# A change to a kernel

A Trainium2 kernel in raw Bass. Each change is traced through the code before it is run; then its result is given, and at the end why.

## The inputs

From the reference program:

~~~python
kernel_name = 'mk_conv_preact_d2_conv_nhwc192_r2_d35baf'
~~~

The reference program's inputs, by name, type and shape:

~~~text
x: float32 [2, 128, 128, 96]
L0_conv_w_qkv: float32 [1, 1, 96, 288]
L0_conv_b_qkv: float32 [288]
L0_conv_w_dw: float32 [3, 3, 1, 288]
L0_conv_b_dw: float32 [288]
L0_conv_temperature: float32 [1, 4, 1, 1]
L0_conv_w_out: float32 [1, 1, 96, 96]
L0_conv_b_out: float32 [96]
~~~

## The kernel

This version passes the check below. Parts that the changes do not touch are left out, as marked.

~~~python
from contextlib import ExitStack
import concourse.bass as bass
from concourse import mybir
ALU = mybir.AluOpType
ACT = mybir.ActivationFunctionType
X = mybir.AxisListType.X
F32 = mybir.dt.float32
F16 = mybir.dt.float16
BF16 = mybir.dt.bfloat16
I32 = mybir.dt.int32
U32 = mybir.dt.uint32
P = 128
B, H, W, C = 2, 128, 128, 96
HEADS = 4
HC = C // HEADS
CV = C + 1
GN = 32
GC = C // GN
TAPS = [(dy, dx) for dy in range(3) for dx in range(3)]
WSCALE = 1024.0
# ... lines 21 to 23 left out
KK = 9
MR = MC * KK
HM, WM = W - 2, C - 2
# ... lines 27 to 29 left out
PADW = W + 2
XCR = C + 6
QROWS = 32
# ... lines 33 to 35 left out
HH = C // 2
SLOTS = 12
SLOT = 8 * PADW
V_TERMS = ((0, 2, ALU.subtract), (1, 2, ALU.add), (2, 1, ALU.subtract), (3, 1, ALU.subtract))
# ... lines 40 to 43 left out
class Count:
    def __init__(self, eng, sem):
        self.eng, self.sem, self.n = eng, sem, 0
    def done(self, ins):
# ... lines 48 to 50 left out
    def then_wait(self, ins):
        self.eng.wait_ge(self.sem, self.done(ins))
def chunk_stats(nc, img, row, stats, q, groups):
    for g in groups:
        last = nc.vector.bn_stats(stats[:, g, bass.ds(q, 1), :].rearrange("p a s -> p (a s)"),
                                  img[:, bass.ds(row, QROWS), GC * g:GC * g + GC])
# ... lines 57 to 90 left out
STACKS, STACKS_C = 4, 9
def stack_weights(eng, hi, lo, wa, wb, wc, sem, sem_c):
    def move(dst, src, sem):
        eng.dma_start(dst, src).then_inc(sem, 16)
    by_dx = lambda t, lines, dx: t[lines].rearrange("p (a b) o -> p a b o", b=3)[:, :, dx, :]
    move(wa[0:C], hi[0:C], sem)
    move(wa[C:P], hi[0:32], sem)
    move(wb[0:C], lo[0:C], sem)
    move(wb[C:P], hi[32:64], sem)
    for dx in range(3):
        move(wc[32 * dx:32 * dx + 32], by_dx(hi, slice(64, C), dx), sem_c)
        move(wc[C + dx:C + dx + 1], by_dx(hi, slice(C, CV), dx), sem_c)
        move(wc[C + 3 + dx:C + 4 + dx], by_dx(lo, slice(C, CV), dx), sem_c)
def prepare(nc, k, ins, x, img):
    with ExitStack() as ctx:
        sb = lambda n, s, d: ctx.enter_context(nc.sbuf_tensor(n, s, d))
        sem = lambda n: ctx.enter_context(nc.semaphore(n))
        w_aug = sb("w_aug", [CV, 3 * C], F32)
# ... lines 109 to 114 stand in the diff
        wqk_lo = sb("wqk_lo", [CV, 12, 2 * C], F16)
        ones_row = sb("ones_row", [1, SLOT + 2], F16)
# ... lines 117 to 128 stand in the diff
            sp.dma_start(w_aug[0:C, :], ins["w_qkv"].rearrange("a b c o -> (a b c) o")).then_inc(weights_in, 16)
            sp.dma_start(w_aug[C:CV, :], ins["b_qkv"].rearrange("(a o) -> a o", a=1)).then_inc(weights_in, 16)
            w_dw = ins["w_dw"].rearrange("a b c o -> c (a b o)")
            sp.dma_start(dw_all[0:C].rearrange("p t o -> p (t o)"), w_dw.to_broadcast([C, KK * 3 * C])
                         ).then_inc(weights_in, 16)
# ... lines 134 to 140 stand in the diff
                             .to_broadcast([HC, 1])).then_inc(weights_in, 16)
            for q in range(NQ):
                sp.dma_start(img[:, QROWS * q:QROWS * (q + 1), :], x[0][:, QROWS * q:QROWS * (q + 1), :]
                             ).then_inc(x_in[q], 16)
            sp.wait_ge(lined, 2)
# ... lines 146 to 154 left out
        def _(pool):
# ... lines 156 to 184 left out
            nc.gpsimd.affine_select(k["same_block"][:, :], k["same_block"][:, :], [[MC, KK], [0, MC]],
                                    ALU.is_ge, 0.0, base=MC - 1, channel_multiplier=-1).then_inc(pooled, 1)
            nc.gpsimd.memset(k["edge"][0:C, :], 0.0)
            nc.gpsimd.memset(ones_row[:, :], 0.0)
# ... lines 189 to 195 stand in the diff
            dve.wait_ge(pooled, 1)
            nc.vector.tensor_scalar(k["minus_ident"][:, :], k["ident"][:, :], -1.0, None, ALU.mult)
            nc.vector.tensor_copy(k["ident16"][:, :], k["ident"][:, :])
# ... lines 199 to 224 left out
            for h in range(2):
                for a in range(2):
                    at, of = slice(C * h + HH * a, C * h + HH * a + HH), slice(C * a + HH * h, C * a + HH * h + HH)
# ... lines 228 to 233 left out
            centre = w_full[C:CV, 4, 0:2 * C].rearrange("p (h a c) -> p h a c", h=2, a=2)
# ... lines 235 to 243 left out
            dve.sem_inc(made, 1)
            dve.wait_ge(rounded, 1)
            nc.vector.scalar_tensor_tensor(wqk_lo[:, 0:3], g(0), WSCALE, wqk_hi[:, 0:3], ALU.mult, ALU.subtract)
            nc.vector.scalar_tensor_tensor(wqk_lo[:, 9:12], g(2), WSCALE, wqk_hi[:, 9:12], ALU.mult, ALU.subtract)
            dve.wait_ge(rounded, 2)
# ... lines 249 to 258 stand in the diff
            c.then_wait(last)
        @block.scalar
        def _(act):
            act.wait_ge(made, 1)
# ... lines 263 to 265 left out
            act.wait_ge(made, 2)
            nc.scalar.activation(wqk_hi[:, 3:9], w_mid[:].rearrange("p i t o -> p (i t) o"), ACT.Copy,
                                 scale=0.5 * WSCALE).then_inc(rounded, 1)
        @block.tensor
# ... lines 270 to 289 stand in the diff
    CHUNKS = (3, 2, 0, 1)
    slot_out = [ORDER[n % SLOTS] % SLOTS for n in range(UNITS)]
    C2 = 2 * C
    with ExitStack() as ctx:
        sb = lambda n, s, d: ctx.enter_context(nc.sbuf_tensor(f"{n}{b}", s, d))
        psum = lambda n, s: ctx.enter_context(nc.psum_tensor(f"{n}{b}", s, F32))
        xa = sb("xa", [P, SLOTS, 8, PADW], F16)
# ... lines 297 to 303 stand in the diff
        mom_c = sb("mom_c", [1, 2, C], F32)
        mom_t = sb("mom_t", [C, 2], F32)
        side = sb("side", [P, 2, 2, C2], F32)
        td = sb("td", [P, 2, 2, C2], F32)
        y = sb("y_s", [P, 2, 2, C2], F32)
        qk = sb("qk", [P, 4, 2, 2 * C2], F16)
        gram = sb("gram", [C, 2, C2], F32)
        g_sum = sb("g_sum", [C, 2, C], F32)
        diag = sb("diag", [C, 2, C], F32)
# ... lines 313 to 324 stand in the diff
        wfa, wfb = sb("wfa", [P, 12, C], F16), sb("wfb", [P, 12, C], F16)
        wfc = sb("wfc", [XCR, 4, C], F16)
        ps = [psum(f"ps_a{j}_", [P, 2, 512]) for j in range(2)]
# ... lines 328 to 338 stand in the diff
        flat = lambda t, u: in_slot(t, u % SLOTS)
        dram = lambda t, u: t[:, SLOT * u:SLOT * u + SLOT]
# ... lines 341 to 346 stand in the diff
        def _(sp):
            def load_rows(u):
                if b == 0:
                    return
                if u >= 2:
                    sp.wait_ge(turned, u)
                sp.dma_start(img[:, rows_of(u), :], x[b][:, rows_of(u), :]).then_inc(rows_ready[u % 2], 16)
            def spread(u):
# ... lines 355 to 367 stand in the diff
                u, slot, done = AGAIN[m], slot_out[m], parts_in[(UNITS + m) % 3]
                sp.wait_ge(outs, m + 1)
                sp.wait_ge(done, reloads_seen(m))
                for t, d, n in ((xa, v_dram[0], P), (xb, v_dram[1], P), (xc, v_dram[2], C)):
                    sp.dma_start(in_slot(t, slot)[0:n], dram(d, u)).then_inc(done, 16)
            for u in range(4):
                load_rows(u)
# ... lines 375 to 393 stand in the diff
                rows = slice(QROWS * q, QROWS * q + QROWS)
                sp.dma_start(x1_dram[:, QROWS * C * q:QROWS * C * (q + 1)],
                             img[:, rows, :].rearrange("p a c -> p (a c)")).then_inc(x1_out, 16)
# ... lines 397 to 400 left out
            for j in range(len(AGAIN) // 8, NQ):
                store(j)
# ... lines 403 to 438 stand in the diff
                if n >= 2:
                    pool.wait_ge(evac, n - 1)
                nc.gpsimd.tensor_tensor(td[:, n % 2, :, 0:C], m(0), m(1), ALU.add)
                nc.gpsimd.tensor_tensor(td[:, n % 2, :, C:C2], m(0), m(1), ALU.subtract).then_inc(o_t, 1)
        @block.vector
        def _(dve):
            c = Count(dve, dve_own)
            group_stats(nc, dve, c, k["stats"], k["dev"], part, ps_s, mom, stat_ready, stat_summed, stat_rooted)
            c.then_wait(nc.vector.tensor_copy(mom_c[0:1].rearrange("p m (g j) -> p m g j", j=GC),
# ... lines 448 to 481 stand in the diff
                nc.vector.tensor_tensor(td[:, s, 1], side[:, s, 0], side[:, s, 1], ALU.subtract).then_inc(d_made, 1)
                dve.wait_ge(d_made, n + 1)
                dve.wait_ge(t_made, n + 1)
# ... lines 485 to 487 left out
                nc.vector.tensor_tensor(y[:, s], ps[s][:, 0, 0:2 * C2].rearrange("p (r o) -> p r o", r=2), td[:, s],
                                        ALU.add).then_inc(y_made, 1)
            def qk_low(n):
                dve.wait_ge(qk_hi, n + 1)
                if n >= 4:
# ... lines 493 to 515 stand in the diff
            half = lambda t, h: t[0:C, 0, C * h:C * h + C]
            both = lambda t: t[0:C, 0, 0:C2].rearrange("p (h o) -> p h o", h=2)
            c.then_wait(nc.vector.tensor_tensor(g_sum[:], gram[:, :, 0:C], gram[:, :, C:C2], ALU.add))
            c.then_wait(nc.vector.tensor_tensor(g_sum[:], both(ps[0]), g_sum[:], ALU.add))
            c.then_wait(nc.vector.tensor_tensor(diag[:], g_sum[:], k["ident"][0:C, 0:C].unsqueeze(1)
                                                .to_broadcast([C, 2, C]), ALU.mult))
# ... lines 522 to 526 left out
            nc.vector.tensor_tensor(small[:, 0, :], inv[0:HH, 2, :], k["temp"][:, :], ALU.mult)
# ... lines 528 to 536 left out
            c.then_wait(nc.vector.tensor_reduce(small[:, 1, :], sc[:], X, ALU.max))
            c.then_wait(nc.vector.tensor_scalar(small[:, 2, :], small[:, 1, :], -1.0, None, ALU.mult))
# ... lines 539 to 559 stand in the diff
                nc.vector.scalar_tensor_tensor(rows, ps[n % 2][:, 0, 0:2 * C2].rearrange("p (j r) -> p j r", j=2), 1.0 / WSCALE, rows, ALU.mult, ALU.add
                                               ).then_inc(o_a, 1)
            def inner_rows(n):
                dve.wait_ge(o_a, n + 1)
                dve.wait_ge(o_t, n + 1)
                rows = img[:, 4 * ORDER[n]:4 * ORDER[n] + 4, :].rearrange("p (j r) c -> p j (r c)", j=2)
# ... lines 566 to 577 left out
            for j, i in ((NQ - 2, PER - 1),) + tuple((NQ - 1, i) for i in range(PER)):
                q = CHUNKS[j]
                dve.wait_ge(evac, (j + 1) * PER)
                last = chunk_stats(nc, img, q * QROWS, k["stats"], q, range(GN // PER * i, GN // PER * (i + 1)))
            c.then_wait(last)
        @block.scalar
# ... lines 584 to 597 stand in the diff
                    act.wait_ge(t_made, n - 1)
                    act.wait_ge(d_made, n - 1)
                nc.scalar.activation(side[:, n % 2], ps[n % 2][:, 1, 0:2 * C2].rearrange("p (r o) -> p r o", r=2),
                                     ACT.Copy).then_inc(s_made, 1)
            def qk_high(n):
                act.wait_ge(y_made, n + 1)
                if n >= 4:
# ... lines 605 to 618 stand in the diff
                                 ).then_inc(gram_out, 1)
            act.wait_ge(att, 1)
# ... lines 621 to 642 stand in the diff
                    act.wait_ge(o_t, n - 1)
                nc.scalar.activation(side[:, n % 2, :, 0:C2], ps[n % 2][:, 1, 0:2 * C2].rearrange("p (j r) -> p j r", j=2), ACT.Copy, scale=1.0 / WSCALE
                                     ).then_inc(o_s, 1)
        @block.tensor
        def _(pe):
# ... lines 648 to 650 left out
            def turn(u):
                rows_in(u)
                if u >= 2:
                    pe.wait_ge(normed, u)
                elif u == 1:
                    pe.wait_ge(normed, 1)
                for r in range(3 if u == UNITS - 1 else 4):
                    last = nc.tensor.transpose(ps_w[0:C, u % 2, r * W:r * W + W], img[:, 4 * u + 1 + r, :],
                                               k["ident"][:, :])
                last.then_inc(turned, 1)
# ... lines 661 to 690 left out
            nc.tensor.transpose(ps_w[0:C, 1, 0:W], img[:, 0, :], k["ident"][:, :]).then_inc(turned, 1)
            turn(0)
            group_stats_sums(nc, pe, k, part, ps_s, stat_ready, stat_summed)
            pe.wait_ge(mom_row, 1)
            for j in range(2):
                last = nc.tensor.matmul(ps[0][0:C, 0, j:j + 1], mom_c[0:1, j, :], k["ident"][0:1, 0:1], start=True,
                                        stop=True)
# ... lines 698 to 713 stand in the diff
                grams(n)
            nc.tensor.matmul(ps_g[0:C, 0:2 * C2], k["zeros"][:, 0:C], k["zeros"][:, 0:2 * C2], start=False,
# ... lines 716 to 718 left out
                last = nc.tensor.transpose(ps[0][0:C, 0, C * h:C * h + C], gram[:, h, C:C2], k["ident"][0:C, 0:C])
            last.then_inc(att_pe, 1)
            pe.wait_ge(att, 2)
            for h in range(2):
                last = nc.tensor.transpose(ps[1][0:C, 0, C * h:C * h + C], g_sum[:, h, :], k["ident"][0:C, 0:C])
# ... lines 724 to 747 stand in the diff
                last = nc.tensor.matmul(ps[0][:, j, 0:4 * C], k["zeros"][:, 0:P], k["zeros"][:, 0:4 * C], start=False,
                                        stop=True, skip_group_check=True)
            last.then_inc(outs, 1)
            for n in range(1, UNITS):
# ... lines 752 to 763 left out
def motif_grams(nc, b, k, img, x_after, f_dram, x1_out, att_sems, sems):
    CHUNK = 24
    COLS = CHUNK + 2
    PIECE = 12
    PIECES = C // PIECE
    UNITS = C // 2
# ... lines 770 to 772 left out
    XP = W + 2
    TCOLS = MG * COLS * CK
    LAG = 2
    with ExitStack() as ctx:
        sb = lambda n, s, d: ctx.enter_context(nc.sbuf_tensor(f"{n}{b}", s, d))
        split = [sb(f"split{s}_", [P, 2, XP, PIECE], F16) for s in range(2)]
# ... lines 779 to 809 left out
        def places(u):
            q = min(u // PER_CHUNK, C // CHUNK - 1)
            at = [(q, 2 * u - CHUNK * q)]
# ... lines 813 to 815 left out
        def _(sp):
# ... lines 817 to 827 left out
            for q in range(NQ):
                rows = slice(QROWS * q, QROWS * q + QROWS)
# ... lines 830 to 841 left out
        def _(act):
            group_stats_root(nc, act, k, sums(), mom, summed, rooted)
            def high(j):
                act.wait_ge(normed, j + 1)
                if j >= 2:
                    act.wait_ge(turn_lo, PER_PIECE * (j - 1))
                nc.scalar.activation(half(j, 0), piece(j), ACT.Copy).then_inc(hi_done, 1)
# ... lines 849 to 873 left out
        def _(pe):
# ... lines 875 to 878 left out
            def turn(u):
                if u == 0:
                    pe.wait_ge(cleared, 4)
                if u % PER_PIECE == 0:
                    pe.wait_ge(hi_done, u // PER_PIECE + 1)
                    pe.wait_ge(lo_done, u // PER_PIECE + 1)
                for h, ps, out_, done in ((0, ps_hi, out_hi, turn_hi), (1, ps_lo, out_lo, turn_lo)):
                    if u >= 2:
                        pe.wait_ge(out_, u - 1)
                    for j in range(6):
                        c_, ki = 2 * u + j // 3, j % 3
                        last = nc.tensor.transpose(ps[u % 2][:].bitcast(F16)[:, P * j:P * j + P],
                                                   split[(u // PER_PIECE) % 2][:, h, ki:ki + W, c_ % PIECE],
                                                   k["ident16"][:, :])
                    last.then_inc(done, 1)
# ... lines 894 to 896 left out
            def gram(m, groups=range(MG)):
                q = min(m // 8, 3)
                s, at = q % 2, 3 * m - CHUNK * q
# ... lines 900 to 952 left out
            nc.tensor.matmul(ps_a[0][0:MR, 0:MG * MC], k["ident"][0:MR, 0:MR],
                             k["own_big"][:].rearrange("p g d -> p (g d)"), start=True, stop=False)
# ... lines 955 to 958 left out
            nc.tensor.transpose(ps_a[1][0:MG, 0:MR], mn[:, :], k["ident"][0:MR, 0:MR]).then_inc(post_pe, 1)
# ... lines 960 to 964 left out
        def _(dve):
            c = Count(dve, own)
            group_stats(nc, dve, c, k["stats"], k["dev"], part, sums(), mom, ready, summed, rooted)
            def norm(j):
                for g in range(PIECE // GC * j, PIECE // GC * (j + 1)):
                    fg = img[:, :, GC * g:GC * g + GC]
                    last = nc.vector.tensor_scalar(fg, fg, mom[:, 0, g:g + 1], mom[:, 1, g:g + 1], ALU.subtract,
                                                   ALU.mult)
                last.then_inc(normed, 1)
# ... lines 974 to 1051 left out
def motif_terms(nc, b, k, x, f_dram, x1_dram, out, gram_sems):
    R = SLAB
    N = SLABS
    SLOTS = 4
# ... lines 1056 to 1058 left out
    with ExitStack() as ctx:
        sb = lambda n, s, d: ctx.enter_context(nc.sbuf_tensor(f"{n}{b}", s, d))
        sem = lambda n: ctx.enter_context(nc.semaphore(f"{n}{b}"))
# ... lines 1062 to 1070 left out
        scale = sb("scale", [P, KK], F32)
# ... lines 1072 to 1079 left out
        moved = [sem(f"moved{s}_") for s in range(2)]
# ... lines 1081 to 1083 left out
        after = {i: number[(i, KK - 1)] + 1 for i in range(N)}
        last_row = lambda i: min(R * i + R - 1, HM - 1)
# ... lines 1086 to 1110 left out
        def _(sp):
            def load_rows(dst, src, i, sem_):
                sp.dma_start(dst[:, i % SLOTS, :], src[:, R * i * C:(R * i + R) * C]).then_inc(sem_[i % SLOTS], 16)
# ... lines 1114 to 1171 left out
        def _(dve):
# ... lines 1173 to 1198 left out
            def own_patches(i):
# ... lines 1200 to 1205 left out
                rows = [(slice(top, end), 3.0)]
# ... lines 1207 to 1229 left out
        def _(act):
            act.wait_ge(scaled, 1)
            for n, (i, sh) in enumerate(steps):
# ... lines 1233 to 1235 left out
                nc.scalar.activation(rnd_m[:, n % 2], prod[:, n % PRODS], ACT.Identity,
                                     bias=k["plus_round"][:, 0:1], scale=scale[:, sh:sh + 1]).then_inc(rm_done, 1)
# ... lines 1238 to 1240 left out
                nc.scalar.activation(rnd[:, n % RNDS], rnd_m[:, n % 2], ACT.Identity,
                                     bias=k["minus_round"][:, 0:1]).then_inc(rnd_done, 1)
        @block.tensor
        def _(pe):
            for n, (i, sh) in enumerate(steps):
                dx = TAPS[sh][1]
# ... lines 1247 to 1256 left out
                    nc.tensor.matmul(o(m), k["ident"][:, :], rnd[:, n % RNDS, BR * m:BR * m + BR, :], start=False,
                                     stop=False, skip_group_check=True)
# ... lines 1259 to 1263 left out
def build(nc, x, w_qkv, b_qkv, w_dw, b_dw, temperature, w_out, b_out, out):
# ... lines 1265 to 1268 left out
    ins = dict(w_qkv=w_qkv, b_qkv=b_qkv, w_dw=w_dw, b_dw=b_dw, temperature=temperature, w_out=w_out, b_out=b_out)
    with ExitStack() as ctx:
        sb = lambda n, s, d: ctx.enter_context(nc.sbuf_tensor(n, s, d))
        k = dict(
            ident=sb("ident", [P, P], F32), minus_ident=sb("minus_ident", [P, P], BF16),
# ... lines 1274 to 1276 left out
            own_block=sb("own_block", [P, 2, KK], F32), pick=sb("pick", [P, 2, 3], F32),
            same_head=sb("same_head", [C, C], F32), same_block=sb("same_block", [MR, MR], F32),
            order3=sb("order3", [CW, 3, MR], F32), ident16=sb("ident16", [P, P], F16), own=sb("own8", [MR, MC], F32), iota=sb("iota", [P, 32], F32),
# ... lines 1280 to 1290 stand in the diff
        att_sems = {n: ctx.enter_context(nc.semaphore(n)) for n in ATT_SEMS}
        for b in range(B):
            with nc.sbuf_tensor(f"img{b}", [P, H, C], F32) as img:
# ... lines 1294 to 1315 left out
~~~

## The check

Each version is built for the chip and then run in the instruction-level simulator with its race detector on. The run must end, and the outputs must be finite and agree with the reference within bounds. A version can fail by a data race, a semaphore race, a deadlock, NaN or inf, wrong values, a read of memory that it has not written, or a refusal by the build. The simulator fills memory that was never written with NaN and refuses most reads of bytes that still belong to an earlier tile.

## Change 1, to the kernel above

~~~diff
--- before.py
+++ after.py
@@ -109,6 +109,8 @@
         dw_all = sb("dw_all", [CV, KK, 3 * C], F32)
         b_dw = sb("b_dw_row", [CV, 3 * C], F32)
         w_full = sb("w_full", [CV, KK, 3 * C], F32)
+        wv_t = sb("wv_t", [C, KK, CV], F32)
+        wv_sum = sb("wv_sum", [C, 3, CV], F32)
         w_sum = sb("w_sum", [CV, 3, 2 * C], F32)
         w_mid = sb("w_mid", [CV, 2, 3, 2 * C], F32)
         wqk_hi = sb("wqk_hi", [CV, 12, 2 * C], F16)
@@ -117,12 +119,12 @@
         edge_row = sb("edge_row", [1, PADW], F16)
         plane_i = sb("plane_i", [P, 1], I32)
         iota_i = sb("iota_i", [P, 32], I32)
-        ps_wv = ctx.enter_context(nc.psum_tensor("ps_wv", [HH, 4, 512], F32))
+        ps_wv = ctx.enter_context(nc.psum_tensor("ps_wv", [C, 2, 512], F32))
         weights_in = sem("weights_in")
         x_in = [sem(f"x_in{q}") for q in range(NQ)]
-        zeroed, pooled, made, rounded, turned, dve_own, split, stacked, stacked_c, lined, moved = (
+        zeroed, pooled, made, rounded, turned, dve_own, split, stacked, stacked_c, lined, moved, wv_out = (
             sem(n) for n in ("pre_zeroed", "pre_pooled", "pre_made", "pre_rounded", "pre_turned", "pre_dve",
-                             "pre_split", "pre_stacked", "pre_stacked_c", "pre_lined", "pre_moved"))
+                             "pre_split", "pre_stacked", "pre_stacked_c", "pre_lined", "pre_moved", "pre_wv"))
         block = ctx.enter_context(nc.Block())
         @block.sync
         def _(sp):
@@ -134,7 +136,7 @@
             sp.dma_start(dw_all[C:CV].rearrange("p t o -> p (t o)"), w_dw).then_inc(weights_in, 16)
             sp.dma_start(b_dw[C:CV, :], ins["b_dw"].rearrange("(a o) -> a o", a=1)).then_inc(weights_in, 16)
             sp.dma_start(k["w_out"][:], ins["w_out"].rearrange("a b (h c) o -> (a b c) h o", h=2)).then_inc(weights_in, 16)
-            sp.dma_start(k["b_out"][C:CV, :], ins["b_out"].rearrange("(a o) -> a o", a=1)).then_inc(weights_in, 16)
+            sp.dma_start(k["b_out"][:, :], ins["b_out"].rearrange("(a o) -> a o", a=1)).then_inc(weights_in, 16)
             for h in range(HEADS):
                 sp.dma_start(k["temp"][HC * (h % 2):HC * (h % 2) + HC, h // 2:h // 2 + 1],
                              ins["temperature"].rearrange("a h b c -> (a b c) h")[:, h:h + 1]
@@ -189,7 +191,18 @@
             nc.gpsimd.memset(edge_row[:, :], 0.0).then_inc(lined, 1)
             pool.wait_ge(lined, 1)
             nc.gpsimd.memset(ones_row[:, 0:SLOT].rearrange("p (j i x) -> p j i x", j=2, i=4)[:, :, 1, 1:W + 1], 2.0)
+            nc.gpsimd.memset(k["last_row"][:], 0.0)
             nc.gpsimd.memset(edge_row[:, 1:W + 1], -1.0).then_inc(lined, 1)
+            pool.wait_ge(lined, 2)
+            nc.gpsimd.memset(k["last_row"][:, 0, C:CV], 1.0)
+            nc.gpsimd.memset(k["last_row"][:, 1, C:CV], -1.0).then_inc(lined, 1)
+            pool.wait_ge(wv_out, 1)
+            nc.gpsimd.tensor_tensor(wv_sum[:], wv_t[:, 0:3, :], wv_t[:, 6:9, :], ALU.add).then_inc(lined, 1)
+            nc.gpsimd.tensor_copy(k["wv_u"][:, 0:3, :], wv_t[:, 0:3, :])
+            nc.gpsimd.tensor_copy(k["wv_u"][:, 9:12, :], wv_t[:, 6:9, :])
+            pool.wait_ge(lined, 4)
+            nc.gpsimd.tensor_tensor(k["wv_u"][:, 3:6, :], wv_sum[:], wv_t[:, 3:6, :], ALU.add)
+            nc.gpsimd.tensor_tensor(k["wv_u"][:, 6:9, :], wv_sum[:], wv_t[:, 3:6, :], ALU.subtract)
         @block.vector
         def _(dve):
             c = Count(dve, dve_own)
@@ -249,10 +262,11 @@
             nc.vector.scalar_tensor_tensor(wqk_lo[:, 3:9], w_mid[:].rearrange("p i t o -> p (i t) o"), 0.5 * WSCALE,
                                            wqk_hi[:, 3:9], ALU.mult, ALU.subtract).then_inc(split, 1)
             dve.wait_ge(turned, 1)
-            for j in range(4):
-                n = min(5, 2 * KK - 5 * j)
-                nc.vector.tensor_copy(k["wv_t"][:].rearrange("p h t c -> p (h t) c")[:, 5 * j:5 * j + n, :],
-                                      ps_wv[:, j, 0:n * CV].rearrange("p (t c) -> p t c", c=CV))
+            for j in range(2):
+                n = min(5, KK - 5 * j)
+                last = nc.vector.tensor_copy(wv_t[:, 5 * j:5 * j + n, :],
+                                             ps_wv[:, j, 0:n * CV].rearrange("p (t c) -> p t c", c=CV))
+            last.then_inc(wv_out, 1)
             for q in range(NQ):
                 dve.wait_ge(x_in[q], 16)
                 last = chunk_stats(nc, img, QROWS * q, k["stats"], q, range(GN))
@@ -270,20 +284,20 @@
         def _(pe):
             pe.wait_ge(pooled, 1)
             pe.wait_ge(made, 1)
-            for j in range(2 * KK):
-                at = 2 * C + HH * (j // KK)
+            for j in range(KK):
                 last = nc.tensor.transpose(ps_wv[:, j // 5, (j % 5) * CV:(j % 5) * CV + CV],
-                                           w_full[:, j % KK, at:at + HH], k["ident"][0:CV, 0:CV])
+                                           w_full[:, j, 2 * C:3 * C], k["ident"][0:CV, 0:CV])
             last.then_inc(turned, 1)
-ATT_SEMS = ("stat_ready", "stat_summed", "stat_rooted", "a_dve", "padded", "ones_in", "turned", "normed", "v0_made",
-            "v_made", "hi_done", "lo_done", "mom_row", "mom_col", "conv_done", "s_made", "t_made", "d_made", "y_made",
+ATT_SEMS = ("stat_ready", "stat_summed", "stat_rooted", "a_dve", "padded", "ones_in", "turned", "normed", "v_made", "hi_done", "lo_done", "mom_row", "mom_col", "conv_done", "s_made", "t_made", "d_made", "y_made",
             "qk_hi", "qk_lo", "gram_done", "gram_out", "att", "att_pe", "att_act", "wf_split", "wf_in", "wfc_in",
             "outs", "o_s", "o_t", "o_a", "evac") \
-    + ("rows_ready0", "rows_ready1", "parts_in0", "parts_in1", "parts_in2", "saved0", "saved1", "saved2")
+    + ("rows_ready0", "rows_ready1", "parts_in0", "parts_in1", "parts_in2", "saved0", "saved1", "saved2",
+       "dup_in0", "dup_in1", "dup_in2", "wfl_in", "wfo_in")
 def attention(nc, b, k, x, img, v_dram, x1_dram, x1_out, sems):
     UNITS = H // 4
     PAIRS = H // 2
-    MOVES = 6
+    MOVES = 5
+    AHEAD = 3
     RELOADS = 3
     AGAIN = list(range(16, UNITS - SLOTS)) + list(range(16))
     ORDER = list(range(24, UNITS)) + list(range(UNITS - SLOTS, 24)) + AGAIN
@@ -297,7 +311,7 @@
         xb = sb("xb", [P, SLOTS, 8, PADW], F16)
         xc = sb("xc", [XCR, SLOTS, 8, PADW], F16)
         z = sb("z", [C, 18, W], F32)
-        vt = sb("vt", [CV, 2, 8, W], F32)
+        vt = sb("vt", [C, 2, 8, W], F32)
         low = sb("low", [C, 3, 8, PADW], F16)
         part = sb("part", [P, 4, GN], F32)
         mom = sb("mom", [P, 2, GN], F32)
@@ -313,12 +327,8 @@
         inv = sb("inv", [C, 3, 2], F32)
         sc = sb("sc", [HH, 2, HH], F32)
         small = sb("small", [HH, 5, 2], F32)
-        probs = sb("probs", [HH, 2, HH], F32)
-        mix = sb("mix", [HH, 2, C], F32)
-        cells = vt[:].rearrange("p s i x -> p (s i x)")
-        wf = cells[:, 0:KK * C].rearrange("p (t o) -> p t o", o=C)
-        wf_sum = cells[:, KK * C:12 * C].rearrange("p (t o) -> p t o", o=C)
-        wf_mid = cells[:, 12 * C:18 * C].rearrange("p (t o) -> p t o", o=C)
+        probs = sb("probs", [HH, 2, C], F32)
+        mix = sb("mix", [C, C], F32)
         cells16 = qk[0:CV].rearrange("p s r o -> p (s r o)")
         wf_hi, wf_lo = (cells16[:, 12 * C * j:12 * C * j + 12 * C].rearrange("p (t o) -> p t o", o=C)
                         for j in range(2))
@@ -328,11 +338,13 @@
         ps_g = psum("ps_g", [P, 512])
         ps_s = psum("ps_s", [P, 2, GN])
         ps_w = psum("ps_w", [P, 2, 512])
-        (stat_ready, stat_summed, stat_rooted, dve_own, padded, ones_in, turned, normed, v0_made, v_made, hi_done,
+        (stat_ready, stat_summed, stat_rooted, dve_own, padded, ones_in, turned, normed, v_made, hi_done,
          lo_done, mom_row, mom_col, conv_done, s_made, t_made, d_made, y_made, qk_hi, qk_lo, gram_done, gram_out, att,
-         att_pe, att_act, wf_split, wf_in, wfc_in, outs, o_s, o_t, o_a, evac) = (sems[n] for n in ATT_SEMS[:34])
+         att_pe, att_act, wf_split, wf_in, wfc_in, outs, o_s, o_t, o_a, evac) = (sems[n] for n in ATT_SEMS[:33])
         rows_ready = [sems[f"rows_ready{j}"] for j in range(2)]
         parts_in = [sems[f"parts_in{j}"] for j in range(3)]
+        dup_in = [sems[f"dup_in{j}"] for j in range(3)]
+        wfl_in, wfo_in = sems["wfl_in"], sems["wfo_in"]
         saved = [sems[f"saved{j}"] for j in range(3)]
         spreads = [len(range(j, UNITS, 3)) for j in range(3)]
         in_slot = lambda t, s: t[:, s].rearrange("p i x -> p (i x)")
@@ -341,6 +353,10 @@
         def reloads_seen(m):
             r = (UNITS + m) % 3
             return 16 * MOVES * spreads[r] + 16 * RELOADS * (len(range(r, UNITS + m, 3)) - spreads[r])
+        WF_SCALE = (WSCALE, 0.5 * WSCALE, 0.5 * WSCALE, WSCALE)
+        wf_bank = lambda i: (ps_w[:, i, :] if i < 2 else ps[1][:, i - 2, :])
+        wf_at = lambda i: wf_bank(i)[0:CV, 0:3 * C].rearrange("p (t o) -> p t o", o=C)
+        by_dx = lambda t, lines, dx: t[lines].rearrange("p (a b) o -> p a b o", b=3)[:, :, dx, :]
         rows_of = lambda u: slice(0 if u == 0 else 4 * u + 1, min(4 * u + 5, H))
         block = ctx.enter_context(nc.Block())
         @block.sync
@@ -355,13 +371,13 @@
                 sp.wait_ge(lo_done, u + 1)
                 lo = lambda c, d: low[32 * c:32 * c + 32, u % 3].rearrange("p i x -> p (i x)")[:, d:SLOT]
                 done = parts_in[u % 3]
-                sp.dma_start(flat(xb, u)[0:C], flat(xa, u)[0:C]).then_inc(done, 16)
                 sp.dma_start(flat(xa, u)[C:P], lo(0, 0)).then_inc(done, 16)
                 sp.dma_start(flat(xb, u)[C:P], lo(1, 0)).then_inc(done, 16)
                 for dx in range(3):
                     sp.dma_start(flat(xc, u)[32 * dx:32 * dx + 32, 0:SLOT - dx], lo(2, dx)).then_inc(done, 16)
             def save(u):
                 sp.wait_ge(parts_in[u % 3], 16 * MOVES * (u // 3 + 1))
+                sp.wait_ge(dup_in[u % 3], 16 * (u // 3 + 1))
                 for t, d, n in ((xa, v_dram[0], P), (xb, v_dram[1], P), (xc, v_dram[2], C)):
                     sp.dma_start(dram(d, u), flat(t, u)[0:n]).then_inc(saved[u // 8], 16)
             def reload(m):
@@ -375,19 +391,22 @@
             sp.dma_start(xc[C:XCR].rearrange("p s i x -> p s (i x)"),
                          k["ones_v"][:, :].unsqueeze(1).to_broadcast([6, SLOTS, SLOT])).then_inc(ones_in, 16)
             sp.wait_ge(padded, 1)
-            load_rows(4)
-            spread(0)
-            load_rows(5)
-            spread(1)
+            for u in range(AHEAD):
+                load_rows(4 + u)
+                spread(u)
             for u in range(UNITS):
-                if u + 6 < UNITS:
-                    load_rows(u + 6)
-                if u + 2 < UNITS:
-                    spread(u + 2)
+                if u + 4 + AHEAD < UNITS:
+                    load_rows(u + 4 + AHEAD)
+                if u + AHEAD < UNITS:
+                    spread(u + AHEAD)
                 if u < UNITS - SLOTS:
                     save(u)
-            sp.wait_ge(wf_split, 1)
-            stack_weights(sp, wf_hi, wf_lo, wfa, wfb, wfc, wf_in, wfc_in)
+            sp.wait_ge(att_act, 7)
+            sp.dma_start(wfa[0:C], wf_hi[0:C]).then_inc(wf_in, 16)
+            sp.dma_start(wfa[C:P], wf_hi[0:32]).then_inc(wf_in, 16)
+            sp.dma_start(wfb[C:P], wf_hi[32:64]).then_inc(wf_in, 16)
+            for dx in range(3):
+                sp.dma_start(wfc[32 * dx:32 * dx + 32], by_dx(wf_hi, slice(64, C), dx)).then_inc(wfc_in, 16)
             def store(j):
                 q = CHUNKS[j]
                 sp.wait_ge(evac, (j + 1) * (QROWS // 4))
@@ -403,36 +422,20 @@
         @block.gpsimd
         def _(pool):
             nc.gpsimd.memset(z[:, 0, :], 0.0)
+            nc.gpsimd.memset(probs[:], 0.0)
             nc.gpsimd.memset(xc[0:C, :, 7, W:PADW], 0.0)
             for col in (0, W + 1):
                 nc.gpsimd.memset(xa[0:C, :, :, col:col + 1], 0.0)
                 last = nc.gpsimd.memset(low[:, :, :, col:col + 1], 0.0)
             last.then_inc(padded, 1)
-            def v_terms(u, which):
-                at, out = 4 * (u % 4), vt[0:C, u % 2].rearrange("p (j i) x -> p i j x", i=4)
-                row = lambda d: z[:, at + d:at + d + 3:2, :]
-                if 0 in which:
-                    pool.wait_ge(normed, u + 2)
-                    if u >= 2:
-                        pool.wait_ge(lo_done, u - 1)
-                for i, (p_, q_, op) in enumerate(V_TERMS):
-                    if i in which:
-                        last = nc.gpsimd.tensor_tensor(out[:, i], row(p_), row(q_), op)
-                if 3 in which:
-                    last.then_inc(v_made, 1)
             def even_sum(n):
                 pool.wait_ge(s_made, n + 1)
                 if n >= 2:
                     pool.wait_ge(y_made, n - 1)
                 nc.gpsimd.tensor_tensor(td[:, n % 2, 0], side[:, n % 2, 0], side[:, n % 2, 1], ALU.add
                                         ).then_inc(t_made, 1)
-            pool.wait_ge(padded, 1)
-            v_terms(1, range(4))
-            v_terms(2, range(4))
             for n in range(PAIRS):
                 even_sum(n)
-                if n // 2 + 3 < UNITS:
-                    v_terms(n // 2 + 3, (0, 1) if n % 2 == 0 else (2, 3))
             for n in range(UNITS):
                 m = lambda j: side[:, n % 2, :, j * C:j * C + C]
                 pool.wait_ge(o_s, n + 1)
@@ -448,34 +451,32 @@
                                               mom[0:1].unsqueeze(3).to_broadcast([1, 2, GN, GC])))
             dve.sem_inc(mom_row, 1)
             dve.wait_ge(mom_col, 1)
-            c.then_wait(nc.vector.tensor_copy(mom_t[:, :], ps[0][0:C, 0, 0:2]))
+            nc.vector.tensor_scalar(mom_t[:, 0:1], ps[0][0:C, 0, 0:1], -1.0, None, ALU.mult)
+            c.then_wait(nc.vector.tensor_copy(mom_t[:, 1:2], ps[0][0:C, 0, 1:2]))
+            dve.sem_inc(mom_col, 1)
             dve.wait_ge(padded, 1)
-            def scaled(rows, src):
-                return nc.vector.tensor_scalar(z[:, rows, :].rearrange("p r x -> p (r x)"), src, mom_t[:, 0:1],
-                                               mom_t[:, 1:2], ALU.subtract, ALU.mult)
-            def norm(u):
-                dve.wait_ge(turned, u + 2)
-                if u >= 4:
-                    dve.wait_ge(v_made, u - 3)
-                s, at = u % 2, 4 * (u % 4) + 2
-                n = 3 if u == UNITS - 1 else 4
-                if n == 3:
-                    nc.vector.memset(z[:, at + 3, :], 0.0)
-                if u % 4 == 3 and n == 4:
-                    scaled(slice(0, 2), ps_w[0:C, s, 2 * W:4 * W])
-                scaled(slice(at, at + n), ps_w[0:C, s, 0:n * W]).then_inc(normed, 1)
-            def first_terms():
-                dve.wait_ge(normed, 2)
-                out = vt[0:C, 0].rearrange("p (j i) x -> p i j x", i=4)
+            def v_terms(u, which=range(4)):
+                at, out = 4 * (u % 4), vt[:, u % 2].rearrange("p (j i) x -> p i j x", i=4)
+                row = lambda d: z[:, at + d:at + d + 3:2, :]
+                if 0 in which:
+                    if u == UNITS - 1:
+                        nc.vector.memset(z[:, at + 5, :], 0.0).then_inc(padded, 1)
+                        dve.wait_ge(padded, 2)
+                    dve.wait_ge(normed, u + 2)
+                    if u >= 2:
+                        dve.wait_ge(hi_done, u - 1)
                 for i, (p_, q_, op) in enumerate(V_TERMS):
-                    last = nc.vector.tensor_tensor(out[:, i], z[:, p_:p_ + 3:2, :], z[:, q_:q_ + 3:2, :], op)
-                last.then_inc(v0_made, 1)
+                    if i in which:
+                        last = nc.vector.tensor_tensor(out[:, i], row(p_), row(q_), op)
+                if 3 in which:
+                    last.then_inc(v_made, 1)
             def low_part(u):
                 dve.wait_ge(hi_done, u + 1)
                 if u >= 3:
                     dve.wait_ge(parts_in[u % 3], 16 * MOVES * (u // 3))
-                nc.vector.tensor_tensor(low[:, u % 3, :, 1:W + 1], vt[0:C, u % 2], xa[0:C, u % SLOTS, :, 1:W + 1],
-                                        ALU.subtract).then_inc(lo_done, 1)
+                nc.vector.scalar_tensor_tensor(low[:, u % 3, :, 1:W + 1], vt[:, u % 2], mom_t[:, 1:2],
+                                               xa[0:C, u % SLOTS, :, 1:W + 1], ALU.mult, ALU.subtract
+                                               ).then_inc(lo_done, 1)
             def rows_out(n):
                 s = n % 2
                 dve.wait_ge(s_made, n + 1)
@@ -493,23 +494,22 @@
                     dve.wait_ge(gram_done, n - 3)
                 nc.vector.tensor_tensor(qk[:, n % 4, :, C2:2 * C2], y[:, n % 2], qk[:, n % 4, :, 0:C2], ALU.subtract
                                         ).then_inc(qk_lo, 1)
-            dve.wait_ge(turned, 1)
-            scaled(slice(1, 2), ps_w[0:C, 1, 0:W]).then_inc(normed, 1)
-            norm(0)
-            first_terms()
-            norm(1)
-            low_part(0)
-            norm(2)
-            low_part(1)
-            norm(3)
+            v_terms(0)
+            v_terms(1)
+            for u in range(AHEAD):
+                low_part(u)
+                if u + 2 < AHEAD + 1:
+                    v_terms(u + 2)
             for u in range(UNITS):
                 rows_out(2 * u)
-                if u + 4 < UNITS:
-                    norm(u + 4)
+                if u + 1 + AHEAD < UNITS:
+                    v_terms(u + 1 + AHEAD, (0, 1))
                 qk_low(2 * u)
                 rows_out(2 * u + 1)
-                if u + 2 < UNITS:
-                    low_part(u + 2)
+                if u + AHEAD < UNITS:
+                    low_part(u + AHEAD)
+                if u + 1 + AHEAD < UNITS:
+                    v_terms(u + 1 + AHEAD, (2, 3))
                 qk_low(2 * u + 1)
             dve.wait_ge(gram_out, 1)
             dve.wait_ge(att_pe, 1)
@@ -539,21 +539,16 @@
             dve.sem_inc(att, 1)
             dve.wait_ge(att_act, 2)
             c.then_wait(nc.vector.reciprocal(small[:, 4, :], small[:, 3, :]))
-            c.then_wait(nc.vector.tensor_tensor(probs[:], probs[:], small[:, 4, :].unsqueeze(2)
-                                                .to_broadcast([HH, 2, HH]), ALU.mult))
+            for h in range(2):
+                of = slice(HH * h, HH * h + HH)
+                last = nc.vector.tensor_scalar(probs[:, h, of], probs[:, h, of], small[:, 4, h:h + 1], None, ALU.mult)
+            c.then_wait(last)
             dve.sem_inc(att, 1)
-            dve.wait_ge(att_act, 4)
-            c.then_wait(nc.vector.tensor_tensor(wf[C:CV, 4, :], wf[C:CV, 4, :], k["b_out"][C:CV, :], ALU.add))
-            c.then_wait(nc.vector.tensor_tensor(wf_sum[:, :], wf[:, 0:3, :], wf[:, 6:9, :], ALU.add))
-            nc.vector.tensor_tensor(wf_mid[:, 0:3], wf_sum[:, :], wf[:, 3:6, :], ALU.add)
-            c.then_wait(nc.vector.tensor_tensor(wf_mid[:, 3:6], wf_sum[:, :], wf[:, 3:6, :], ALU.subtract))
-            dve.sem_inc(att, 1)
-            dve.wait_ge(att_act, 5)
-            nc.vector.scalar_tensor_tensor(wf_lo[:, 0:3], wf[:, 0:3], WSCALE, wf_hi[:, 0:3], ALU.mult, ALU.subtract)
-            nc.vector.scalar_tensor_tensor(wf_lo[:, 9:12], wf[:, 6:9], WSCALE, wf_hi[:, 9:12], ALU.mult, ALU.subtract)
-            dve.wait_ge(att_act, 6)
-            nc.vector.scalar_tensor_tensor(wf_lo[:, 3:9], wf_mid[:, :], 0.5 * WSCALE,
-                                           wf_hi[:, 3:9], ALU.mult, ALU.subtract).then_inc(wf_split, 1)
+            for i in range(4):
+                dve.wait_ge(att_act, 4 + i)
+                nc.vector.scalar_tensor_tensor(wf_lo[:, 3 * i:3 * i + 3, :], wf_at(i), WF_SCALE[i],
+                                               wf_hi[:, 3 * i:3 * i + 3, :], ALU.mult, ALU.subtract
+                                               ).then_inc(wf_split, 1)
             def outer_rows(n):
                 dve.wait_ge(outs, n + 1)
                 rows = img[:, 4 * ORDER[n]:4 * ORDER[n] + 4, :].rearrange("p (j r) c -> p j (r c)", j=2)
@@ -584,14 +579,27 @@
         def _(act):
             group_stats_root(nc, act, k, ps_s, mom, stat_summed, stat_rooted)
             def high(u):
-                if u == 0:
-                    act.wait_ge(v0_made, 1)
-                else:
-                    act.wait_ge(v_made, u)
+                act.wait_ge(v_made, u + 1)
                 if u >= SLOTS:
                     act.wait_ge(conv_done, 2 * (u - SLOTS) + 2)
                     act.wait_ge(saved[(u - SLOTS) // 8], 16 * 3 * min(8, UNITS - SLOTS - (u - SLOTS) // 8 * 8))
-                nc.scalar.activation(xa[0:C, u % SLOTS, :, 1:W + 1], vt[0:C, u % 2], ACT.Copy).then_inc(hi_done, 1)
+                nc.scalar.activation(xa[0:C, u % SLOTS, :, 1:W + 1], vt[:, u % 2], ACT.Identity, scale=mom_t[:, 1:2]
+                                     ).then_inc(hi_done, 1)
+            def duplicate(u):
+                act.wait_ge(hi_done, u + 1)
+                act.dma_start(flat(xb, u)[0:C], flat(xa, u)[0:C]).then_inc(dup_in[u % 3], 16)
+            def centred(rows, src):
+                return nc.scalar.activation(z[:, rows, :].rearrange("p r x -> p (r x)"), src, ACT.Identity,
+                                            bias=mom_t[:, 0:1])
+            def norm(u):
+                act.wait_ge(turned, u + 2)
+                if u >= 3:
+                    act.wait_ge(v_made, u - 2)
+                s, at = u % 2, 4 * (u % 4) + 2
+                n = 3 if u == UNITS - 1 else 4
+                if u % 4 == 3 and n == 4:
+                    centred(slice(0, 2), ps_w[0:C, s, 2 * W:4 * W])
+                centred(slice(at, at + n), ps_w[0:C, s, 0:n * W]).then_inc(normed, 1)
             def inner(n):
                 act.wait_ge(conv_done, n + 1)
                 if n >= 2:
@@ -605,14 +613,26 @@
                     act.wait_ge(gram_done, n - 3)
                 nc.scalar.activation(qk[:, n % 4, :, 0:C2], y[:, n % 2], ACT.Copy).then_inc(qk_hi, 1)
             act.wait_ge(padded, 1)
-            high(0)
-            high(1)
+            act.wait_ge(mom_col, 2)
+            act.wait_ge(turned, 1)
+            centred(slice(1, 2), ps_w[0:C, 1, 0:W]).then_inc(normed, 1)
+            for u in range(3):
+                norm(u)
+            for u in range(AHEAD):
+                high(u)
+                duplicate(u)
+                if u + 3 < AHEAD + 2:
+                    norm(u + 3)
             for u in range(UNITS):
                 inner(2 * u)
-                if u + 2 < UNITS:
-                    high(u + 2)
+                if u + AHEAD < UNITS:
+                    high(u + AHEAD)
                 qk_high(2 * u)
+                if u + AHEAD < UNITS:
+                    duplicate(u + AHEAD)
                 inner(2 * u + 1)
+                if u + AHEAD + 2 < UNITS:
+                    norm(u + AHEAD + 2)
                 qk_high(2 * u + 1)
             act.wait_ge(gram_done, PAIRS + 1)
             nc.scalar.activation(gram[:], ps_g[0:C, 0:2 * C2].rearrange("p (h o) -> p h o", h=2), ACT.Copy
@@ -621,22 +641,20 @@
             nc.scalar.activation(inv[:, 1, :], inv[:, 0, :], ACT.Sqrt).then_inc(att_act, 1)
             act.wait_ge(att, 3)
             for h in range(2):
-                last = nc.scalar.activation(probs[:, h, :], sc[:, h, :], ACT.Exp, bias=small[:, 2, h:h + 1],
-                                            accum_out=small[:, 3, h:h + 1])
+                last = nc.scalar.activation(probs[:, h, HH * h:HH * h + HH], sc[:, h, :], ACT.Exp,
+                                            bias=small[:, 2, h:h + 1], accum_out=small[:, 3, h:h + 1])
             last.then_inc(att_act, 1)
             act.wait_ge(att_pe, 3)
-            nc.scalar.activation(mix[:], ps[0][0:HH, 1, 0:C2].rearrange("p (h o) -> p h o", h=2), ACT.Copy
-                                 ).then_inc(att_act, 1)
-            act.wait_ge(att_pe, 4)
-            nc.scalar.activation(wf[:, 0:5, :], ps_w[0:CV, 0, 0:5 * C].rearrange("p (t o) -> p t o", o=C), ACT.Copy)
-            nc.scalar.activation(wf[:, 5:9, :], ps_w[0:CV, 1, 0:4 * C].rearrange("p (t o) -> p t o", o=C),
-                                 ACT.Copy).then_inc(att_act, 1)
-            act.wait_ge(att_act, 4)
-            nc.scalar.activation(wf_hi[:, 0:3], wf[:, 0:3], ACT.Copy, scale=WSCALE)
-            nc.scalar.activation(wf_hi[:, 9:12], wf[:, 6:9], ACT.Copy, scale=WSCALE).then_inc(att_act, 1)
-            act.wait_ge(att, 5)
-            nc.scalar.activation(wf_hi[:, 3:9], wf_mid[:, :], ACT.Copy,
-                                 scale=0.5 * WSCALE).then_inc(att_act, 1)
+            nc.scalar.activation(mix[:, :], ps[0][0:C, 1, 0:C], ACT.Copy).then_inc(att_act, 1)
+            for i in range(4):
+                act.wait_ge(att_pe, 4 + i)
+                nc.scalar.activation(wf_hi[:, 3 * i:3 * i + 3, :], wf_at(i), ACT.Copy, scale=WF_SCALE[i]
+                                     ).then_inc(att_act, 1)
+            act.wait_ge(wf_split, 4)
+            act.dma_start(wfb[0:C], wf_lo[0:C]).then_inc(wfl_in, 16)
+            for t, at in ((wf_hi, C), (wf_lo, C + 3)):
+                for dx in range(3):
+                    act.dma_start(wfc[at + dx:at + dx + 1], by_dx(t, slice(C, CV), dx)).then_inc(wfo_in, 16)
             for n in range(UNITS):
                 act.wait_ge(outs, n + 1)
                 if n >= 2:
@@ -698,16 +716,17 @@
             last.then_inc(mom_col, 1)
             nc.tensor.matmul(ps_g[0:C, 0:2 * C2], k["zeros"][:, 0:C], k["zeros"][:, 0:2 * C2], start=True,
                              stop=False, skip_group_check=True)
-            for u in range(1, 5):
+            for u in range(1, AHEAD + 3):
                 turn(u)
             pe.wait_ge(ones_in, 16)
             LAG = 2
             for u in range(UNITS):
                 pe.wait_ge(parts_in[u % 3], 16 * MOVES * (u // 3 + 1))
+                pe.wait_ge(dup_in[u % 3], 16 * (u // 3 + 1))
                 for n in (2 * u, 2 * u + 1):
                     conv_qk(n)
-                    if n % 2 == 0 and u + 5 < UNITS:
-                        turn(u + 5)
+                    if n % 2 == 0 and u + 3 + AHEAD < UNITS:
+                        turn(u + 3 + AHEAD)
                     if n >= LAG:
                         grams(n - LAG)
             for n in range(PAIRS - LAG, PAIRS):
@@ -724,24 +743,29 @@
             last.then_inc(att_pe, 1)
             pe.wait_ge(att, 4)
             for h in range(2):
-                last = nc.tensor.matmul(ps[0][0:HH, 1, C * h:C * h + C], probs[:, h, :], k["w_out"][:, h, :],
-                                        start=True, stop=True)
+                last = nc.tensor.matmul(ps[0][0:C, 1, 0:C], probs[:, h, :], k["w_out"][:, h, :], start=(h == 0),
+                                        stop=(h == 1))
             last.then_inc(att_pe, 1)
             pe.wait_ge(att_act, 3)
-            for t in range(KK):
-                for h in range(2):
-                    last = nc.tensor.matmul(ps_w[0:CV, t // 5, (t % 5) * C:(t % 5) * C + C], k["wv_t"][:, h, t, :],
-                                            mix[:, h, :], start=(h == 0), stop=(h == 1))
-            last.then_inc(att_pe, 1)
+            for i in range(4):
+                for dx in range(3):
+                    out = wf_bank(i)[0:CV, C * dx:C * dx + C]
+                    centre = i in (1, 2) and dx == 1
+                    if centre:
+                        nc.tensor.matmul(out, k["last_row"][:, i - 1, :], k["b_out"][:, :], start=True, stop=False)
+                    last = nc.tensor.matmul(out, k["wv_u"][:, 3 * i + dx, :], mix[:, :], start=not centre, stop=True)
+                last.then_inc(att_pe, 1)
             def at(n, j):
                 return lambda i: ps[n % 2][:, PLACE[i][0], C2 * j + C * PLACE[i][1]:C2 * j + C * PLACE[i][1] + C]
             for j in range(2):
                 nc.tensor.matmul(ps[0][:, j, 0:4 * C], k["zeros"][:, 0:P], k["zeros"][:, 0:4 * C], start=True,
                                  stop=False, skip_group_check=True)
-            pe.wait_ge(wf_in, 16 * STACKS)
+            pe.wait_ge(wf_in, 16 * 3)
+            pe.wait_ge(wfl_in, 16)
             for j in range(2):
                 conv(at(0, j), ORDER[0], slot_out[0], j, wfa, wfb, wfc, stacks=(0, 1), opened=True)
-            pe.wait_ge(wfc_in, 16 * STACKS_C)
+            pe.wait_ge(wfc_in, 16 * 3)
+            pe.wait_ge(wfo_in, 16 * 6)
             for j in range(2):
                 conv(at(0, j), ORDER[0], slot_out[0], j, wfa, wfb, wfc, stacks=(2,), opened=True)
             for j in range(2):
@@ -1280,11 +1304,11 @@
             group_base=sb("group_base", [P, 1], F32), plane_f=sb("plane_f", [P, 1], F32),
             iota_less=sb("iota_less", [P, KK], F32), own_big=sb("own_big", [MR, MG, MC], F32),
             row_base=sb("row_base", [P, SLABS], F32), second_block=sb("second_block", [P, KK], F32), first_part=sb("first_part", [P, KK], F32),
-            temp=sb("temp", [HH, 2], F32), w_out=sb("w_out_s", [HH, 2, C], F32), b_out=sb("b_out_s", [CV, C], F32),
+            temp=sb("temp", [HH, 2], F32), w_out=sb("w_out_s", [HH, 2, C], F32), b_out=sb("b_out_s", [1, C], F32),
             wa=sb("wa", [P, 12, 2 * C], F16), wb=sb("wb", [P, 12, 2 * C], F16), wc=sb("wc", [XCR, 4, 2 * C], F16),
             ones_v=sb("ones_v", [6, SLOT], F16), edge=sb("edge", [XCR, W], F16),
             stats=sb("stats", [P, GN, NQ, 6], F32), dev=sb("dev", [P, GN, 2 * NQ], F32),
-            wv_t=sb("wv_t", [HH, 2, KK, CV], F32),
+            wv_u=sb("wv_u", [C, 12, CV], F32), last_row=sb("last_row", [1, 2, CV], F32),
         )
         x1_out = [ctx.enter_context(nc.semaphore(f"x1_out{b}")) for b in range(B)]
         gram_sems = {n: ctx.enter_context(nc.semaphore(n)) for n in GRAM_SEMS}
~~~

### Trace

1. Hunks in order.
 - prepare: new `wv_t`, `wv_sum`; `ps_wv` becomes [96,2,512]; semaphore `wv_out`; `b_out` moves to partition 0; Pool builds `last_row` and `wv_u`, with `lined` now reaching 4; DVE evacuates 2 banks; PE does 9 transposes.
 - ATT_SEMS: `v0_made` goes; `dup_in0..2`, `wfl_in`, `wfo_in` arrive. MOVES=5, AHEAD=3.
 - attention buffers: `vt` on 96 partitions; `probs` [48,2,96]; `mix` [96,96]; the `wf` aliases go.
 - SP: the xb copy leaves `spread`; `save` also waits `dup_in`; the weight DMAs are re-split.
 - Pool loses `v_terms` and gains the memset of `probs`. DVE takes `v_terms`. ACT takes `norm` and `duplicate`.
 - Tail: PE forms the four weight lines in ps_w[0], ps_w[1], ps[1][0], ps[1][1].
 - k: `b_out` [1,C], `wv_u`, `last_row`.

2. prepare, PE and DVE. `ps_wv[:, j // 5, (j % 5) * CV:...]` for j=0..8 ends at 5*97=485 floats, inside a 512-float bank. The input [97,96] gives output [96,97]. DVE waits `turned` 1, copies 5 then 4 taps, and the second copy raises `wv_out`. VectorE queues are FIFO, so that increment covers both copies.

3. Pool and `lined`. Increments: edge_row zero (1), edge_row -1 (2), last_row -1 (3), wv_sum (4). SP's `wait_ge(lined, 2)` can be met first only by the second, since 3 is issued after Pool's own wait for 2. The zeroing of `last_row` precedes the instruction carrying increment 2, on partition 0 alone, hence one Q7 core. `wait_ge(lined, 4)` covers `wv_sum`. Do the last Pool writes reach PE? They carry no increment, but Pool later raises `padded` from the same cores, ACT and DVE wait on it, and PE reads `wv_u` after `att_act` 3. Old `wv_t`/`wv_sum` bytes would fall under xa/xb, which attention writes only after prepare's block has ended. Ordered.

4. Semaphore list. Names from stat_ready to evac number 33, matching `ATT_SEMS[:33]` and the unpacking. How the list is cleared between batches is in left-out lines.

5. z ring. `norm(u)` writes rows 4(u%4)+2..+5, plus rows 0,1 when u%4=3. Those rows are last read by `v_terms(u-3)`, which brings v_made to u-2; the code has `act.wait_ge(v_made, u - 2)`. u=3: rows 0,1 were read by v_terms(0), v_made 1. u=4: rows 2..5 were read by v_terms(0) and (1), v_made 2. u=31: norm writes 14..16 and DVE zeroes `z[:, at + 5]`=17, then waits `padded` 2. Row 17's previous writer norm(27) and readers in v_terms(27) are past. Pool's `padded` increment precedes DVE's, because DVE waited for 1. `normed` is u+2 after norm(u), which is what v_terms(u) waits for.

6. vt ring. v_terms(u) overwrites what high(u-2) and low_part(u-2) read. `dve.wait_ge(hi_done, u - 1)` covers the first; DVE order covers the second: v_terms(2) follows low_part(0), v_terms(3) follows low_part(1), v_terms(4) follows low_part(2), and in the loop v_terms(u+4) follows low_part(u+2). low_part's read of vt after DVE's own write is fenced through v_made, high and hi_done.

7. mom_t. DVE writes -mean and rstd, waits its own count, raises mom_col to 2, and ACT waits 2. DVE's wait for 1 can be met only by PE. Algebra: z=x-mean, padding is zero, and the linear terms are scaled by rstd in `high` and `low_part`. Same value as before.

8. DMA counters. `spread` has 2+3=5 moves, so MOVES agrees. Could spread(u+3), on the same semaphore and issued before save(u), fill save's count? It waits lo_done u+4, and low_part(u+3) waited parts_in for 80*(u//3+1), so spread(u) has fully landed. For dup_in: duplicate(u+3) follows qk_high(2u), which needs y_made from conv 2u, which PE starts only after dup_in for u. Hence at most one copy is in flight per `dup_in` semaphore, in line with the Trainium skill's DMA page, which advises one semaphore per in-flight slot.

9. Slot reuse. high(u) for u>=12 waits conv_done 2(u-12)+2 and saved; save waited on both parts and dup. duplicate(u) follows high(u) on ACT with `hi_done` u+1, so it reads finished xa and writes a free xb slot. Reads of pad columns follow Pool's `padded`.

10. Deadlock, prologue. PE: turn(1) waits normed 1, turn(2) 2, ... turn(5) 5, i.e. norm(3). ACT: norm 0,1,2, high(0), norm(3) (turned 5 from turn(3), v_made 1), high(1), norm(4) (v_made 2), high(2). DVE: v0, v1, low0, v2 (normed 4, hi_done 1), low1, v3 (normed 5, hi_done 2), low2. SP, second batch: load_rows(4) waits turned 4, spread(0), load_rows(5) waits 5, spread(1), load_rows(6) waits 6 = turn(4), spread(2). Each has its producer earlier; norm(4) needs rows 4, loaded before spread(0).

11. Loop trip u. PE's turn(u+6) needs normed u+6 = norm(u+4), ACT trip u-1. ACT's norm(u+5) needs turn(u+5), PE trip u-1. v_terms(u+4) needs norm(u+4). high(u+3) needs v_terms(u+3), DVE trip u-1. SP's load_rows(u+7) needs turn(u+5). At trip 9, high(12) waits for saves 0..7, issued by SP through trip 7. At trip 25, high(28) waits for four saves, 16..19. Last trips: the conditions stop at 31. No cycle.

12. Attention end. `probs` is zeroed before `padded`; Exp fills only each h block, so two accumulating matmuls give block rows of `mix`: h=0 starts, h=1 adds. att_act: Sqrt 1, Exp 2, mix 3, lines 4..7. att_pe: 3, then 4..7. att reaches 4 for PE.

13. Weight lines. Each is 288 floats in its own bank. Centre: `last_row` x `b_out` opens with start, then the wv_u product adds with start False; nothing else starts in between, so the PSUM page's bit-clearing rule is kept. Signs +1 for g0+g2+g1 and -1 for g0+g2-g1 match adding bias to tap 4; scales match the former 1024/512.

14. Bank conflicts. DVE reads wf_at(i) only after ACT finished it; PE is then in another bank. ps[1] is rewritten by unit 1's convolution. Is DVE done reading it? PE waits `wfl_in` 16, whose DMA follows `wait_ge(wf_split, 4)`. ps[0] zeroing follows att_act 3. Closed.

15. Stacks. wfa hi + hi[0:32], wfb lo + hi[32:64], wfc three slices plus rows 96..98 hi and 99..101 lo: 3, 1, 3 and 6 DMAs, waited as 48, 16, 48, 96. All rows are written before use. The HWDGE queues on SP and ACT take plain copies.

16. Space. attention: probs +384 B, mix -384 B; k shrinks by 1552 B; prepare grows by 3104 B beside a much smaller set of buffers. PSUM use falls in prepare.

17. Nothing found fails. The riskiest new access is the xb copy on ACT's queue; it is closed by `pe.wait_ge(dup_in[u % 3], ...)` together with its place after `qk_high(2 * u)`. The second is DVE's read of ps[1], closed by `wfl_in`. Left-out lines (semaphore clearing, rows_in, conv) leave a small residue. The forecast is a pass.

Verdict before the run: it passes the check (chance of passing: 86 in 100).

### Result

The version failed with a data race.

~~~text
RaceCondition: Single-core race (core 0)
WRITE(vt0) without proper synchronization with prior op READ(vt0) which is DVE instruction #199, but this WRITE is only synchronized with DVE instructions through #194.
Prior Instruction I-1173 : DVE TensorScalarPtr wait:S[hi_done]>=1 out=[dt.float16@low0_set+1:[[3120, 96], [130, 8], [1, 128]]] in=[dt.float32@vt0_set:[[2048, 96], [1, 1024]], dt.float32@mom_t0_set+1:[[2, 96], [1, 1]], dt.float16@xa0_set+1:[[12480, 96], [130, 8], [1, 128]]] op0=AluOpType.mult reverse0=False op1=AluOpType.subtract reverse1=False apply_transpose=False is_tensor_scalar_addr=False is_scalar_tensor_tensor=True is_tensor_tensor_scan=False negate_second_output=False  update:S[lo_done]++1
Current Instruction I-1176 : DVE TensorTensor wait:S[hi_done]>=1 out=[dt.float32@vt0_set:[[2048, 96], [512, 2], [1, 128]]] in=[dt.float32@z0_set+1024:[[2304, 96], [256, 2], [1, 128]], dt.float32@z0_set+1280:[[2304, 96], [256, 2], [1, 128]]] op=AluOpType.subtract 
~~~

## Trying a fix

The message names two DVE instructions on `vt0`. I-1173, waiting `hi_done` 1, is `low_part(0)`, which reads vt half 0. I-1176 starts at z element 1024, row 8, so it is the first term of `v_terms(2)` and overwrites that half. Its `dve.wait_ge(hi_done, u - 1)` shows only that ACT's `high(0)` has read it, and `hi_done` 1 was already met before the DVE read #199; DVE is synchronized only through #194. Change 1 moved `v_terms` from Pool to DVE and replaced Pool's `lo_done` wait by this one, trusting queue order. A repair must wait for the completion of `low_part(u - 2)`, which is `lo_done` at u - 1. Inside `v_terms` one line serves `v_terms(3)` too; in the loop each `rows_out` already waits on DVE's own `d_made`.

~~~diff
--- before.py
+++ after.py
@@ -466,4 +466,5 @@
                     if u >= 2:
                         dve.wait_ge(hi_done, u - 1)
+                        dve.wait_ge(lo_done, u - 1)
                 for i, (p_, q_, op) in enumerate(V_TERMS):
                     if i in which:
~~~

The u - 1st increment of `lo_done` comes from `low_part(u - 2)`, the last reader of the half that `v_terms(u)` overwrites. That call stands earlier in DVE's program for every u from 2, so the wait cannot deadlock, and later increments are ordered after it. No space or count changes. The z ring, the `padded` fence for row 17 and the duplicate counters hold on recount. The remaining risk is a fault later in attention that this early stop hid. Chance of passing: 85 in 100.

The patched version passed the check.

The run confirms the missing edge: with the wait on `lo_done` the patched version passed, though it was not run on a chip. The patch cures the fault and gives up no part of the change. In the loop `rows_out` already supplies the order through `d_made`, so the new wait matters in the prologue. The kept `hi_done` wait is now implied, since `low_part(u - 2)` itself waits for `hi_done` u - 1. The code shows no other place to mend.

## Why change 1 failed

The deciding rule behind the message: a write needs a wait or an explicit drain behind the prior read, even when both are DVE instructions, and program order on DVE does not count. Before the change, Pool wrote the units from 1 on, and from unit 2 on it did so behind `pool.wait_ge(lo_done, u - 1)`.

Chip harm was not run. The Trainium skill's Vector page reports stale same-engine reads after writes when no semaphore stands between them; the pair here is the other order, a write after a read. Whether silicon could be harmed stays unclear.

The trace in hindsight. Step 6 went wrong. It named the exact pair and closed it with "DVE order covers the second: v_terms(2) follows low_part(0)". That takes issue order on one engine for completion, with no waited semaphore behind it.

The printed code gave the warning. The removed Pool guard was on `lo_done`, the new one is on `hi_done`, and the same file repeatedly makes DVE wait for itself, as in `c.then_wait(...)` and `dve.wait_ge(d_made, n + 1)`. `high(0)` waits for `v_made` 1, which does not depend on `low_part(0)`, so its `hi_done` increment cannot carry knowledge of that read.

Step 16 is mislabelled too. In prepare, `wv_t` adds 9*97*4 = 3492 B and `wv_sum` adds 1164 B, 4656 B together; 3104 B is what remains after k shrinks by 1552 B. The verdict does not depend on it.

Steps 5 and 8, on the z ring and the DMA counters, named no second fault, and the patched version passed.

To carry over. When a buffer's writer moves onto an engine that also reads it, keep a wait on a semaphore increment that is ordered after the old read. The reader's own increment serves, and so does one by a later compute instruction of the same engine, as `d_made` does in the loop. Under this race detector program order alone does not serve, nor does another reader's increment that does not depend on that read.
